# A change to a kernel

A Trainium2 kernel in raw Bass. Each change is traced through the code before it is run; then its result is given, and at the end why.

## The inputs

From the reference program:

~~~python
kernel_name = 'mk_xattn_ffn_d1_seqx_r4_aa7a8a'
~~~

The reference program's inputs, by name, type and shape:

~~~text
x: float32 [4, 512, 512]
ctx_2048: float32 [4, 512, 512]
L0_xattn_ln_w: float32 [512]
L0_xattn_ln_b: float32 [512]
L0_xattn_wq: float32 [2048, 512]
L0_xattn_wq_scale: float32 []
L0_xattn_q_in_scale: float32 [512]
L0_xattn_wqx: float32 [2048, 512]
L0_xattn_wqx_scale: float32 []
L0_xattn_qx_in_scale: float32 [512]
L0_xattn_wk: float32 [1024, 512]
L0_xattn_wk_scale: float32 []
L0_xattn_k_in_scale: float32 [512]
L0_xattn_wv: float32 [1024, 512]
L0_xattn_wv_scale: float32 []
L0_xattn_v_in_scale: float32 [512]
L0_xattn_w_kv_x: float32 [2048, 512]
L0_xattn_qln_w: float32 [128]
L0_xattn_qln_b: float32 [128]
L0_xattn_kln_w: float32 [128]
L0_xattn_kln_b: float32 [128]
L0_xattn_qxln_w: float32 [128]
L0_xattn_qxln_b: float32 [128]
L0_xattn_kxln_w: float32 [128]
L0_xattn_kxln_b: float32 [128]
L0_xattn_wproj: float32 [512, 4096]
L0_xattn_proj_w_scale: float32 []
L0_xattn_proj_in_scale: float32 []
L0_xattn_proj_smooth: float32 [4096]
L0_ffn_wq_gate: int32 [1408, 512]
L0_ffn_s_gate: float32 [1408]
L0_ffn_wq_up: int32 [1408, 512]
L0_ffn_s_up: float32 [1408]
L0_ffn_wq_down: int32 [512, 1408]
L0_ffn_s_down: float32 [512]
~~~

## The kernel

This version passes the check below. Parts that the changes do not touch are left out, as marked.

~~~python
import itertools
from contextlib import ExitStack
import numpy as np
import concourse.bass as bass
from concourse import mybir
F32 = mybir.dt.float32
BF16 = mybir.dt.bfloat16
I16 = mybir.dt.int16
I32 = mybir.dt.int32
ALU = mybir.AluOpType
ACT = mybir.ActivationFunctionType
AX_X = mybir.AxisListType.X
P = 128
B, T, DM = 4, 512, 512
NTOK = B * T
G, D = 8, 128
HPG = 2
NH = G * HPG
CH = DM // P
TT = T // P
HID = 1408
HC = HID // P
SETS = 4
GW = 8 * D
WP_HALF = 2 * NH // 2
HEADS = 2 * HPG
UNITS = HEADS * TT
TILES = 2 * TT
EPS = 1e-5
FP8_MAX = 448.0
EXPONENT = 0x7F80
MIN_BINADE = 2.0 ** -6
KEEP4 = 24.0
MAX_BINADE = 256.0
PP_BUFS = 4
PT_BUFS = 4
FREE = 1
W_FREE = 2
QUANT_STEPS = 4
COLS = {}
# ... lines 41 to 44 left out
NCOLS = sum(n for _, n in COLS.values())
def block_kernel(nc, x, ctx_t, w_group, w_proj, w_gate, w_up, w_down, cols, s_down, out):
    x_tiles = x.rearrange("(b t p) d -> b p t d", b=B, p=P)
    out_tiles = out.rearrange("(b t p) d -> b t p d", b=B, p=P)
    ctx_chunks = ctx_t.rearrange("(c p) t -> p c t", p=P)
    wg_chunks = w_group.rearrange("g (c p) n -> g c p n", p=P)
    heads_dram = nc.dram_tensor("quantised_heads", (B, G, P, HEADS * T), BF16, kind="Internal").ap()
    smooth_dram = nc.dram_tensor("inverse_smooth", (G, HEADS * D), F32, kind="Internal").ap()
    stack = ExitStack()
    with stack:
        def sb(name, shape, dt):
            return stack.enter_context(nc.sbuf_tensor(name, shape, dt))
        def psum(name):
            return stack.enter_context(nc.psum_tensor(name, [P, 512], F32))
        def sem(name):
            return stack.enter_context(nc.semaphore(name))
# ... lines 61 to 67 left out
        w_raw = sb("w_raw", [P, 2 * GW], F32)
# ... lines 69 to 106 left out
        RB = (SETS + 2) * CH * T
        PART, PAR = CH * GW, 2 * CH * GW
        xq, ctx_hi, ctx_lo = [], [], []
        carve = Carve(wide)
        for _ in range(B):
# ... lines 112 to 114 left out
        W_FIRST = B * RB
# ... lines 116 to 124 left out
        x_res = carve([TT, DM], F32)
        wp_high = home(W_FIRST + PAR)([WP_HALF, DM], BF16)
        wgu = home(RB)([CH, 2 * HID], BF16)
        carve = home(2 * RB)
        wd = carve([HC, DM], BF16)
# ... lines 130 to 132 left out
        heads_in = home(3 * RB)([G, HEADS, T], BF16)
# ... lines 134 to 136 left out
        def wp_rows(r, n):
            half, at = divmod(r, WP_HALF)
            return (wp_high if half else wp_low)[:, at:at + n]
        carve = Carve(local)
        carve.at = 2 * 2 * 2 * 3 * T + 2 * 2 * TT * D
# ... lines 142 to 157 left out
        heads_t = carve([HEADS, T], BF16)
# ... lines 159 to 175 left out
        IN_BANKS = [*ps_o, ps_y]
        ps_up = ps_o
        EARLY_BANKS = [*ps_pj, ps_qt]
        OUT_BANKS = [*EARLY_BANKS, ps_s[1]]
        START_BANKS = [*ps_pj, *ps_s]
        def raw(c):
            return w_raw[:, bass.ds((c % 2) * GW, GW)]
# ... lines 183 to 212 left out
        w_ready = sem("w_ready")
        proj_done = sem("proj_done")
# ... lines 215 to 235 left out
        clipped = sem("clipped")
        heads_done = sem("heads_done")
        heads_stored = sem("heads_stored")
        piece_loaded = [sem(f"piece_loaded{i}") for i in range(2)]
        conv_dve = sem("conv_dve")
        conv_act = sem("conv_act")
        heads_piece = [sem(f"heads_piece{i}") for i in range(2)]
        sdown_in = sem("sdown_in")
        heads_back = sem("heads_back")
        x_back = sem("x_back")
# ... lines 246 to 260 left out
        LN_STEPS = 2 * TT
        ACT_FIRST = 2
        CTX_DIRECT = 2
        CTX_SLOTS = (2, 2, 3, 3, 4, 4, 5, 5)
        def ctx_pieces(b):
            return b + 1 if b < CTX_DIRECT else CTX_DIRECT + CH * (b - CTX_DIRECT + 1)
        WP_PIECES = G * HEADS // 2
        GU_PIECES = 2 * CH * 2
        WD_PIECES = -(-HC // 2)
        DVE_PIECES = WP_PIECES + GU_PIECES // 2
        ACT_PIECES = GU_PIECES // 2 + WD_PIECES
        PIECES = DVE_PIECES + ACT_PIECES
        SLOTS = B * UNITS
        GROUP_TILES = B * TILES
        GROUP_HEADS = B * HEADS
        MAX_LAG, EXP_LAG, LO_LAG, TURN_LAG = 1, 1, 1, 3
        PV_LAG, Y_LAG, HEAD_LAG, STORE_LAG = 5, 6, 10, 12
        SQ_LAG, VAR_LAG, QN_LAG = 1, 1, 2
        QT_SLOTS = (10, 12, 14)
        QK_LAG, FULL_LAG, REST_LAG = 0, 1, 3
        QUANT_LAG, QUANT_END_LAG = 6, 9
        SCALE_CUTS = (0, 3, 7)
        PREP = {"sums": (2, 10, 22, 31), "scale0": (6, 14, 26, 38), "scale1": (7, 15, 27, 39),
                "hi": (9, 17, 32, 41), "lo": (11, 19, 35, 43)}
        EARLY_LOADS, HALF_STEP = 2, 2
        LOADS = (48, 56, 16, 24)
        SMOOTH_SLOT = 36
        UNIT_FREE = PV_LAG
        TAIL = 4 + STORE_LAG
        CONVERT_LAG = 2
        HEADS_SLOT = SLOTS - UNITS
        LOAD_SLOTS = [1 + 2 * n for n in range(DVE_PIECES)]
        LOAD_SLOTS += [HEADS_SLOT + G + n for n in range(ACT_PIECES)]
        CONVERT_SLOTS = [slot + CONVERT_LAG for slot in LOAD_SLOTS]
        X_SLOT = HEADS_SLOT - 8
        CLIP_FIRST = HEADS_SLOT + 2
        OUT_FIRST = CLIP_FIRST + 1
        EARLY_TILES, OUT_STEP, DRAIN_STEP = 3, HEADS, 9
        def out_range(slot):
            def done(s):
                if s < OUT_FIRST:
                    return 0
                n = OUT_STEP * (min(s, SLOTS) - OUT_FIRST) + DRAIN_STEP * max(s - SLOTS, 0)
                return min(n, TT * G * HEADS)
            return range(done(slot), done(slot + 1))
        def slots(last):
            return range(SLOTS + (TAIL if last else 0))
        def unit_at(slot, lag, first):
            u = slot - lag
            return [u] if u < SLOTS and (u >= 0 or not first) else []
        def head_at(slot, lag, first):
            u = slot - lag - (TT - 1)
            return [u // TT] if u % TT == 0 and u < SLOTS and (u >= 0 or not first) else []
        def tile_at(slot, lag, first, last):
            k, odd = divmod(slot - lag - 1, 2)
            n = GROUP_TILES - TILES if last else GROUP_TILES
            return [k] if not odd and k < n and (k >= 0 or not first) else []
        def turn_at(slot, lag, first, last):
            n = GROUP_TILES // TT - (2 if last else 0)
            at = [divmod(slot - lag - first_slot, 2 * TT) for first_slot in QT_SLOTS]
            return [(q, j) for j, (q, rest) in enumerate(at) if rest == 0 and q < n and (q >= 0 or not first)]
        def prep_at(slot, step, last):
            return [c for c in range(CH) if PREP[step][c] == slot and not last]
        def tile_place(k):
            return (k // TILES + 1) % 2, k % TILES
        START_TURN = TT + 1
        def pieces_until(b):
            return CH + 2 * b
        def at_start(t):
            return isinstance(t, int) and t < TILES
        HEAD_OF_TURN = (2, 0, 1)
        GROUP_TURNS = 3 * GROUP_TILES // TT
# ... lines 333 to 335 left out
            return rsmooth[:, bass.ds((group_index % 2) * (HEADS * D) + head * D, D)]
        def tile_bank(i, t):
            return START_BANKS[i % len(START_BANKS)] if at_start(t) else ps_pj[i % 2]
        def late_piece(n):
            if n < WP_PIECES:
                src = w_proj.rearrange("(f p) n -> p f n", p=P)[:, 2 * n:2 * n + 2]
                return src, wp_rows(2 * n, 2), 0.0
            n -= WP_PIECES
            if n < GU_PIECES:
                k, c, half = n // (2 * CH), n // 2 % CH, n % 2
                at = half * (HID // 2)
                src = (w_gate, w_up)[k].rearrange("(c p) n -> p c n", p=P)[:, c:c + 1, at:at + HID // 2]
                return src, wgu[:, c:c + 1, k * HID + at:k * HID + at + HID // 2], -128.0
            n -= GU_PIECES
            rows = slice(2 * n, min(2 * n + 2, HC))
            return w_down.rearrange("(c p) n -> p c n", p=P)[:, rows], wd[:, rows], -128.0
        def piece_raw(n, src):
            rows, width = src.shape[1], src.shape[2]
            view = w_raw[:, (n % 2) * GW:(n % 2) * GW + rows * width].bitcast(src.dtype)
            return view.rearrange("p (r w) -> p r w", w=width)
        def home_free(n):
            if n < WP_PIECES:
                return GROUP_TILES * (G - 1) + TILES
            if n < WP_PIECES + GU_PIECES:
                return GROUP_TILES * (G - 1) + 2 * TILES
            return GROUP_TILES * (G - 1) + 3 * TILES
        block = stack.enter_context(nc.Block())
        @block.sync
        def _(sp):
            for first in (w_loaded, heads_stored, *out_stored):
# ... lines 366 to 375 left out
            def load_ctx(b):
                if 1 <= b < CTX_DIRECT:
                    sp.wait_ge(ctx_lo_done, b)
                if b >= CTX_DIRECT:
                    sp.wait_ge(ln_z, b + 1)
                    sp.wait_ge(ctx_loaded, 16 * b)
                sp.dma_start(ctx_in(b), ctx_chunks[:, :, b * T:(b + 1) * T]).then_inc(ctx_loaded, 16)
# ... lines 383 to 392 left out
            sp.dma_start(rsmooth[:, 0:HEADS * D], smooth_dram[0].partition_broadcast(P)).then_inc(smooth_in, 16)
            load_x(3)
            load_weights(3)
            for b in range(1, B):
                load_ctx(b)
            def load_half(n, half):
                if n > CH:
                    sp.wait_ge(w_half[half], 16 * (n - CH))
                sp.wait_ge(w_ready, n - 1 + W_FREE)
                at = slice(half * (GW // 2), (half + 1) * (GW // 2))
                sp.dma_start(raw(n)[:, at], wg_chunks[n // CH, n % CH][:, at]).then_inc(w_half[half], 16)
            for n in range(CH, CH + EARLY_LOADS):
                for half in range(2):
                    load_half(n, half)
            def group(g, first, last):
                for slot in slots(last):
                    for u in unit_at(slot, TURN_LAG, first):
                        sp.wait_ge(plo_done, SLOTS * g + u + 1)
                        sp.sem_inc(waited_sp, 1)
                        if not first or u >= PT_BUFS:
                            sp.wait_ge(pv_done, SLOTS * g + u - PT_BUFS + 1)
                            sp.sem_inc(waited_sp, 1)
                        sp.dma_start_transpose(pt[:, u % PT_BUFS], pp[:, u % PP_BUFS].rearrange("p h t -> p (h t)"))\
                            .then_inc(pt_landed[u % PT_BUFS], 16)
                    for c, half in itertools.product(range(CH), range(2)):
                        n = CH * (g + (2 if c < EARLY_LOADS else 1)) + c
                        if slot == LOADS[c] + HALF_STEP * half and n < CH * G:
                            load_half(n, half)
                    if slot == SMOOTH_SLOT and not last:
                        sp.wait_ge(y_done, SLOTS * g + UNIT_FREE)
                        rows = smooth_dram[bass.ds(g + 1, 1)].rearrange("o n -> (o n)").partition_broadcast(P)
                        sp.dma_start(rsmooth[:, bass.ds(((g + 1) % 2) * (HEADS * D), HEADS * D)], rows).then_inc(smooth_in, 16)
                    for H in head_at(slot, HEAD_LAG, first):
                        sp.wait_ge(heads_done, GROUP_HEADS * g + H + 1)
                        sp.sem_inc(waited_sp, 1)
                        if not first or H >= HEADS:
                            sp.wait_ge(heads_stored, 16 * (GROUP_HEADS * g + H - HEADS + 1 + FREE))
                            sp.sem_inc(waited_sp, 1)
                        sp.dma_start_transpose(heads_t[:, H % HEADS].rearrange("p (q s) -> p q s", s=P), heads_n[:, H % 2])\
                            .then_inc(turned[H % 2], 16)
                    for H in head_at(slot, STORE_LAG, first):
                        sp.wait_ge(turned[H % 2], 16 * GROUP_HEADS // 2 * g + 16 * (H // 2 + 1))
                        sp.wait_ge(heads_stored, 16 * (GROUP_HEADS * g + H + FREE))
                        h = H % HEADS
                        dst = heads_dram[H // HEADS % B, g + H // GROUP_HEADS][:, h * T:(h + 1) * T]
                        sp.dma_start(dst, heads_t[:, h]).then_inc(heads_stored, 16)
# ... lines 439 to 460 left out
        def _(pe):
# ... lines 462 to 529 left out
            def group(g, first, last):
                for slot in slots(last):
                    for u in unit_at(slot, PV_LAG, first):
                        b, cross = u // UNITS, u // TT % HEADS // HPG
                        pe.wait_ge(pt_landed[u % PT_BUFS], 16 * SLOTS // PT_BUFS * g + 16 * (u // PT_BUFS + 1))
                        pe.wait_ge(y_done, SLOTS * g + u - 1 + UNIT_FREE)
                        acc = ps_o[u % 2][:, 0:D + 1]
                        for tc in range(TT):
                            vh, vl = v_hi[:, b % 2, cross, tc, 0:D + 1], v_lo[:, b % 2, cross, tc]
                            ph, pl = pt[:, u % PT_BUFS, tc], pt[:, u % PT_BUFS, TT + tc]
                            mm(acc, ph, vh, start=(tc == 0), stop=False)
                            mm(acc[:, 0:D], ph, vl, start=False, stop=False)
                            last_mm = mm(acc, pl, vh, start=False, stop=(tc == TT - 1))
                        last_mm.then_inc(pv_done, 1)
                    for u in unit_at(slot, 0, first):
                        b, head, qt = u // UNITS, u // TT % HEADS, u % TT
                        cross, hh = head // HPG, head % HPG
                        turns = GROUP_TURNS * g + 3 * (2 * b + cross)
                        if qt == 0:
                            pe.wait_ge(qklo_done, turns + 1)
                            pe.wait_ge(full_done, turns + 2 + hh)
                        if not first or u >= 2:
                            pe.wait_ge(exp_done, SLOTS * g + u - 1)
                        qs = slice(qt * P, (qt + 1) * P)
                        q_h, q_l = qk_hi[:, b % 2, cross, hh, qs], qk_lo[:, b % 2, cross, hh, qs]
                        k_h, k_l = qk_hi[:, b % 2, cross, 2], qk_lo[:, b % 2, cross, 2]
                        mm(ps_s[u % 2][:], q_h, k_h, start=True, stop=False)
                        mm(ps_s[u % 2][:], q_h, k_l, start=False, stop=False)
                        if qt == 0:
                            pe.wait_ge(qklo_done, turns + 2 + hh)
                        mm(ps_s[u % 2][:], q_l, k_h, start=False, stop=True).then_inc(s_done, 1)
                    for q, j in turn_at(slot, 0, first, last):
                        turn_qk(q, j, GROUP_TURNS * g + 3 * (2 + q) + j, GROUP_TILES * g + TT * (3 + q))
                    for n in out_range(slot) if last else ():
                        tt, f = divmod(n, G * HEADS)
                        if n == 0:
                            pe.wait_ge(conv_dve, WP_PIECES)
                            pe.wait_ge(qn_done, GROUP_TILES * G)
                        if tt == 0 and f % HEADS == 0:
                            pe.wait_ge(clipped, f // HEADS + 1)
                        if tt == 2 and f == 0:
                            pe.wait_ge(full_done, GROUP_TURNS * G)
                        if tt == EARLY_TILES and f == 0:
                            pe.wait_ge(exp_done, SLOTS * G)
                        out_matmul(OUT_BANKS[tt], tt, f)
                    k, half = slot // 2, slot % 2
                    if k < (GROUP_TILES - TILES if last else GROUP_TILES):
                        b, i = k // TILES, k % TILES
                        if k == GROUP_TILES - TILES and half == 0:
                            pe.wait_ge(w_ready, CH * g + 2 * CH + W_FREE)
                        if first and b + 1 < B and i == 0 and half == 0:
                            pe.wait_ge(xq_done, pieces_until(b + 1))
                        if first and b + 1 < B and i == TT and half == 1:
                            pe.wait_ge(ctx_lo_done, ctx_pieces(b + 1))
                        project((b + 1) % B, i, half, (g + 1) % 2 if b == B - 1 else g % 2, GROUP_TILES * g + TILES + k)
            for g in range(G):
                group(g, g == 0, g == G - 1)
            def out_projection(b):
                pe.wait_ge(clipped, G + b)
                for tt in range(TT):
                    if tt >= 2:
                        pe.wait_ge(x1_done, TT * b + tt - 1)
                    for f in range(G * HEADS):
                        out_matmul(ps_s[tt % 2], tt, f)
# ... lines 594 to 623 left out
                last.then_inc(down_done, 1)
            for tt in range(TT):
                turn_z(0, tt)
            pe.wait_ge(conv_dve, DVE_PIECES)
            pe.wait_ge(conv_act, ACT_PIECES)
            gate_up(0)
            with pe.Fori(1, B) as b:
                out_projection(b)
                down(b - 1, 0, True)
                down(b - 1, 1, True)
# ... lines 634 to 643 left out
        def _(act):
# ... lines 645 to 671 left out
            def ctx_part(b):
                act.wait_ge(ctx_loaded, 16 * (b + 1))
                a(ctx_hi[b][:], ctx_in(b), ACT.Copy).then_inc(ctx_hi_done, 1)
# ... lines 675 to 696 left out
            def v_part(b, i, t):
                a(v_hi[:, b % 2, i // TT, i % TT, 0:D], tile_bank(i, t)[:, 3 * D:4 * D], ACT.Copy).then_inc(vhi_done, 1)
            def head_norm(i, t, turns):
                act.wait_ge(vlo_done, t + 1)
                act.wait_ge(rstd_done, t + 1)
                if not isinstance(t, int) or t >= TILES:
                    act.wait_ge(qt_done, turns)
                for h in range(3):
                    hs = slice(h * D, (h + 1) * D)
                    last = a(qn[:, i, hs], tile_bank(i, t)[:, hs], ACT.Copy, scale=head_rstd[:, i % 2, h:h + 1])
                last.then_inc(qn_done, 1)
# ... lines 708 to 722 left out
            def qk_part(q, j, n):
                qk_high(q, j, n)
                qk_whole(q, j, n)
            for i in range(TILES):
                squares(i, i)
                v_part(0, i, i)
                if i >= 1:
# ... lines 730 to 735 left out
                    ctx_part(1)
                if i >= START_TURN:
                    qk_part(-2, i - START_TURN, i - START_TURN)
            head_norm(TILES - 1, TILES - 1, 0)
            ctx_part(2)
            for j in range(3):
                qk_part(-1, j, 3 + j)
            ctx_part(3)
            act.wait_ge(xq_done, pieces_until(B - 1))
            act.wait_ge(ctx_lo_done, CTX_DIRECT)
            def load_piece(n):
                if n == 0:
                    act.wait_ge(w_ready, CH * G + W_FREE)
                elif n >= DVE_PIECES + 2:
                    act.wait_ge(conv_act, n - 1 - DVE_PIECES)
                elif n >= 2:
                    act.wait_ge(conv_dve, n - 1)
                src = late_piece(n)[0]
                act.dma_start(piece_raw(n, src), src).then_inc(piece_loaded[n % 2], 16)
            def convert(n):
                src, dst, offset = late_piece(n)
                act.wait_ge(piece_loaded[n % 2], 16 * (n // 2 + 1))
                act.wait_ge(proj_done, home_free(n))
                a(dst, piece_raw(n, src), ACT.Copy, bias=offset).then_inc(conv_act, 1)
            def load_heads(p):
                if p == 0:
                    act.wait_ge(proj_done, GROUP_TILES * G)
                    act.wait_ge(heads_stored, 16 * (GROUP_HEADS * (G - 1) + HEADS + FREE))
                if p >= 2:
                    act.wait_ge(heads_piece[p % 2], 16 * (p // 2))
                act.dma_start(heads_in[:, p].rearrange("p h t -> p (h t)"), heads_dram[0, p]).then_inc(heads_piece[p % 2], 16)
            def group(g, first, last):
                for slot in slots(last):
                    for k in tile_at(slot, SQ_LAG, first, last):
                        b, i = tile_place(k)
                        t = GROUP_TILES * g + TILES + k
                        squares(i, t)
                        v_part(b, i, t)
                    for q, j in turn_at(slot, FULL_LAG, first, last):
                        qk_whole(q, j, GROUP_TURNS * g + 3 * (2 + q) + j)
                    for c in prep_at(slot, "hi", last):
                        if first and c == 0:
                            act.wait_ge(ctx_lo_done, ctx_pieces(2))
                        weight_hi((g + 1) % 2, c, CH * g + CH + c + 1)
                    if last and slot in CONVERT_SLOTS[DVE_PIECES:]:
                        convert(CONVERT_SLOTS.index(slot))
                    for u in unit_at(slot, EXP_LAG, first):
                        act.wait_ge(max_done, SLOTS * g + u + 1)
                        if not first or u >= 2:
                            act.wait_ge(plo_done, SLOTS * g + u - 1)
                        a(p_exp[:, u % 2], ps_s[u % 2][:], ACT.Exp, bias=neg_max[:, u % 4:u % 4 + 1])
                        if not first or u >= PP_BUFS:
                            act.wait_ge(pt_landed[u % PT_BUFS], 16 * SLOTS // PT_BUFS * g + 16 * (u // PT_BUFS))
                        a(pp[:, u % PP_BUFS, 0], ps_s[u % 2][:], ACT.Exp, bias=neg_max[:, u % 4:u % 4 + 1])\
                            .then_inc(exp_done, 1)
                    if last and slot in LOAD_SLOTS:
                        load_piece(LOAD_SLOTS.index(slot))
                    if last and HEADS_SLOT <= slot < HEADS_SLOT + G:
                        load_heads(slot - HEADS_SLOT)
                    if last and slot == X_SLOT:
                        act.wait_ge(proj_done, home_free(0))
                        act.dma_start(x_res[:], x_tiles[0]).then_inc(x_back, 16)
                    for k in tile_at(slot, QN_LAG, first, last):
                        head_norm(tile_place(k)[1], GROUP_TILES * g + TILES + k, GROUP_TURNS * g + 3 * (1 + k // TT))
                    for q, j in turn_at(slot, QK_LAG, first, last):
                        qk_high(q, j, GROUP_TURNS * g + 3 * (2 + q) + j)
# ... lines 802 to 822 left out
        def _(pool):
# ... lines 824 to 840 left out
            def head_power(i, t):
                pool.wait_ge(red_done, t + 1)
                tt_(head_rstd[:, i % 2, 0:3], sq_sum[:, i % 2, 0:3], minus_half[:, 0:3], ALU.pow).then_inc(rstd_done, 1)
# ... lines 844 to 846 left out
                h = HEAD_OF_TURN[j]
                tt_(qk_lo[:, b, cross, h], qk_full[:, (q + j) % 2], qk_hi[:, b, cross, h], ALU.subtract)\
                    .then_inc(qklo_done, 1)
            for i in range(TILES):
                head_power(i, i)
                if i >= START_TURN:
                    qk_rest(-2, i - START_TURN, i - START_TURN)
            for j in range(3):
                qk_rest(-1, j, 3 + j)
            def group(g, first, last):
                for slot in slots(last):
                    for q, j in turn_at(slot, REST_LAG, first, last):
                        qk_rest(q, j, GROUP_TURNS * g + 3 * (2 + q) + j)
                    for u in unit_at(slot, LO_LAG, first):
                        pool.wait_ge(exp_done, SLOTS * g + u + 1)
                        tt_(pp[:, u % PP_BUFS, 1], p_exp[:, u % 2], pp[:, u % PP_BUFS, 0], ALU.subtract)\
                            .then_inc(plo_done, 1)
                    for k in tile_at(slot, VAR_LAG, first, last):
                        head_power(tile_place(k)[1], GROUP_TILES * g + TILES + k)
            for g in range(G):
                group(g, g == 0, g == G - 1)
            with pool.Fori(0, B) as b:
                power(B + b).then_inc(ln_rstd, 1)
# ... lines 870 to 873 left out
        def _(dve):
# ... lines 875 to 1040 left out
            def clip(view):
                v.tensor_scalar(view, view, FP8_MAX, -FP8_MAX, ALU.min, ALU.max).then_inc(clipped, 1)
            def clip_piece(p):
                dve.wait_ge(heads_piece[p % 2], 16 * (p // 2 + 1))
                clip(heads_in[:, p].rearrange("p h t -> p (h t)"))
            def clip_heads(b):
                dve.wait_ge(heads_back, 16 * b)
                clip(heads_in.rearrange("p g h t -> p (g h t)"))
            def convert(n):
                src, dst, offset = late_piece(n)
                dve.wait_ge(piece_loaded[n % 2], 16 * (n // 2 + 1))
                dve.wait_ge(proj_done, home_free(n))
                v.tensor_scalar(dst, piece_raw(n, src), offset, None, ALU.add).then_inc(conv_dve, 1)
            def group(g, first, last):
                for slot in slots(last):
                    for u in unit_at(slot, Y_LAG, first):
                        dve.wait_ge(pv_done, SLOTS * g + u + 1)
                        v.reciprocal(r_sum[:, u % 4:u % 4 + 1], ps_o[u % 2][:, D:D + 1]).then_inc(rsum_done, 1)
                    for u in unit_at(slot, MAX_LAG, first):
                        dve.wait_ge(s_done, SLOTS * g + u + 1)
                        v.tensor_reduce(neg_max[:, u % 4:u % 4 + 1], ps_s[u % 2][:], AX_X, ALU.max, negate=True)\
                            .then_inc(max_done, 1)
                    for u in unit_at(slot, Y_LAG, first):
                        H, qt = u // TT, u % TT
                        dve.wait_ge(rsum_done, SLOTS * g + u + 1)
                        if u % SLOTS == 0:
                            dve.wait_ge(smooth_in, 16 * (g + u // SLOTS + 1))
                        dve.sem_inc(waited_dve, 1)
                        v.scalar_tensor_tensor(y[:, H % 2, qt * D:(qt + 1) * D], ps_o[u % 2][:, 0:D],
                                               r_sum[:, u % 4:u % 4 + 1],
                                               smooth_rows_of(g + H // GROUP_HEADS, H % HEADS), ALU.mult, ALU.mult)\
                            .then_inc(y_done, 1)
                    for n, at in enumerate(CTX_SLOTS if first else ()):
                        if slot == at:
                            ctx_piece(CTX_DIRECT + n // CH, n % CH)
                    for c in prep_at(slot, "sums", last):
                        weight_sums(c, CH * g + CH + c + 1)
                    if last and CLIP_FIRST <= slot < CLIP_FIRST + G:
                        clip_piece(slot - CLIP_FIRST)
                    if last and slot in CONVERT_SLOTS[:DVE_PIECES]:
                        convert(CONVERT_SLOTS.index(slot))
                    for H in head_at(slot, QUANT_END_LAG, first):
                        dve.wait_ge(total_done, GROUP_HEADS * g + H + 1)
                        if not first or H >= 2:
                            dve.wait_ge(turned[H % 2], 16 * GROUP_HEADS // 2 * g + 16 * (H // 2))
                        v.scalar_tensor_tensor(heads_n[:, H % 2], ps_y[:], -KEEP4, summed, ALU.mult, ALU.add)\
                            .then_inc(heads_done, 1)
                    for piece in range(2):
                        for c in prep_at(slot, f"scale{piece}", last):
                            weight_scale(c, piece, CH * g + CH + c + 1)
                    for c in prep_at(slot, "lo", last):
                        weight_lo((g + 1) % 2, c, CH * g + CH + c + 1)
                    for H in head_at(slot, QUANT_LAG, first):
                        dve.wait_ge(y_done, SLOTS * g + TT * (H + 1) + UNIT_FREE)
                        v.tensor_scalar(ps_y[:, T // 2:T].bitcast(I32), y[:, H % 2].bitcast(I32), EXPONENT << 16 | EXPONENT, None,
                                        ALU.bitwise_and).then_inc(binade_done, 1)
                        dve.wait_ge(binade_done, GROUP_HEADS * g + H + 1)
                        v.tensor_scalar(ps_y[:], ps_y[:, T // 2:T].bitcast(BF16), MIN_BINADE, MAX_BINADE, ALU.max, ALU.min).then_inc(mag_done, 1)
                        dve.wait_ge(mag_done, GROUP_HEADS * g + H + 1)
                        v.scalar_tensor_tensor(summed, ps_y[:], KEEP4, y[:, H % 2], ALU.mult, ALU.add).then_inc(total_done, 1)
                    for k in tile_at(slot, VAR_LAG, first, last):
                        head_squares(tile_place(k)[1], GROUP_TILES * g + TILES + k)
                        v_rest(*tile_place(k), GROUP_TILES * g + TILES + k)
            for g in range(G):
                group(g, g == 0, g == G - 1)
            def x1_at(b, tt):
                if isinstance(b, int):
                    at = (b % 2) * TT * DM + tt * DM
                    return x1[:, at:at + DM]
                return x1[:, bass.ds((b % 2) * (TT * DM) + tt * DM, DM)]
            def residual(b, banks):
                dve.wait_ge(x_back, 16 * (b + 1))
                for tt in range(TT):
                    dve.wait_ge(pj_done, TT * b + tt + 1)
                    v.scalar_tensor_tensor(x1_at(b, tt), banks[tt][:], pscale[:, 0:1], x_res[:, tt], ALU.mult, ALU.add)\
# ... lines 1116 to 1163 left out
def kernel(**inputs):
# ... lines 1165 to 1175 left out
    w_proj = xa["wproj"].T.reshape(2 * NH, D, DM)[order].reshape(2 * NH * D, DM)
# ... lines 1177 to 1202 left out
    args = [nc.dram_tensor(n, v.shape, mybir.dt.from_np(v.dtype), kind="ExternalInput").ap() for n, v in arrays.items()]
    out = nc.dram_tensor("out", (NTOK, DM), F32, kind="ExternalOutput").ap()
# ... lines 1205 to 1208 left out
~~~

## The check

Each version is built for the chip and then run in the instruction-level simulator with its race detector on. The run must end, and the outputs must be finite and agree with the reference within bounds. A version can fail by a data race, a semaphore race, a deadlock, NaN or inf, wrong values, a read of memory that it has not written, or a refusal by the build. The simulator fills memory that was never written with NaN and refuses most reads of bytes that still belong to an earlier tile.

## Change 1, to the kernel above

~~~diff
--- before.py
+++ after.py
@@ -49,6 +49,7 @@
     ctx_chunks = ctx_t.rearrange("(c p) t -> p c t", p=P)
     wg_chunks = w_group.rearrange("g (c p) n -> g c p n", p=P)
     heads_dram = nc.dram_tensor("quantised_heads", (B, G, P, HEADS * T), BF16, kind="Internal").ap()
+    packed = nc.dram_tensor("packed_weights", (P, (G * HEADS + HC) * DM + CH * 2 * HID), BF16, kind="Internal").ap()
     smooth_dram = nc.dram_tensor("inverse_smooth", (G, HEADS * D), F32, kind="Internal").ap()
     stack = ExitStack()
     with stack:
@@ -236,9 +237,13 @@
         clipped = sem("clipped")
         heads_done = sem("heads_done")
         heads_stored = sem("heads_stored")
-        piece_loaded = [sem(f"piece_loaded{i}") for i in range(2)]
-        conv_dve = sem("conv_dve")
-        conv_act = sem("conv_act")
+        pre_in = [sem(f"pre_in{i}") for i in range(3)]
+        pre_done = sem("pre_done")
+        pre_out = [sem(f"pre_out{i}") for i in range(3)]
+        pack_in = [sem(f"pack_in{i}") for i in range(2)]
+        pack_done = sem("pack_done")
+        pack_out = [sem(f"pack_out{i}") for i in range(2)]
+        tail_in = [sem(f"tail_in{i}") for i in range(2)]
         heads_piece = [sem(f"heads_piece{i}") for i in range(2)]
         sdown_in = sem("sdown_in")
         heads_back = sem("heads_back")
@@ -264,12 +269,17 @@
         CTX_SLOTS = (2, 2, 3, 3, 4, 4, 5, 5)
         def ctx_pieces(b):
             return b + 1 if b < CTX_DIRECT else CTX_DIRECT + CH * (b - CTX_DIRECT + 1)
+        GU_AT = G * HEADS * DM
+        WD_AT = GU_AT + CH * 2 * HID
         WP_PIECES = G * HEADS // 2
         GU_PIECES = 2 * CH * 2
         WD_PIECES = -(-HC // 2)
-        DVE_PIECES = WP_PIECES + GU_PIECES // 2
-        ACT_PIECES = GU_PIECES // 2 + WD_PIECES
-        PIECES = DVE_PIECES + ACT_PIECES
+        PIECES = WP_PIECES + GU_PIECES + WD_PIECES
+        OPENING_PIECES = [*range(WP_PIECES), PIECES - 1]
+        GROUP_PIECES = [*range(WP_PIECES, PIECES - 1)]
+        PER_GROUP = 3
+        PACK = ((39, 43, 47, 0), (49, 51, 55, 0), (53, 59, 63, 1))
+        PRE_LAST = (0, 2, 4, 6, 8, 10, 12, 14)
         SLOTS = B * UNITS
         GROUP_TILES = B * TILES
         GROUP_HEADS = B * HEADS
@@ -282,27 +292,30 @@
         SCALE_CUTS = (0, 3, 7)
         PREP = {"sums": (2, 10, 22, 31), "scale0": (6, 14, 26, 38), "scale1": (7, 15, 27, 39),
                 "hi": (9, 17, 32, 41), "lo": (11, 19, 35, 43)}
-        EARLY_LOADS, HALF_STEP = 2, 2
-        LOADS = (48, 56, 16, 24)
+        EARLY_LOADS, HALF_STEP = 1, 2
+        LOADS = (58, 2, 16, 24)
         SMOOTH_SLOT = 36
         UNIT_FREE = PV_LAG
         TAIL = 4 + STORE_LAG
-        CONVERT_LAG = 2
-        HEADS_SLOT = SLOTS - UNITS
-        LOAD_SLOTS = [1 + 2 * n for n in range(DVE_PIECES)]
-        LOAD_SLOTS += [HEADS_SLOT + G + n for n in range(ACT_PIECES)]
-        CONVERT_SLOTS = [slot + CONVERT_LAG for slot in LOAD_SLOTS]
-        X_SLOT = HEADS_SLOT - 8
-        CLIP_FIRST = HEADS_SLOT + 2
-        OUT_FIRST = CLIP_FIRST + 1
-        EARLY_TILES, OUT_STEP, DRAIN_STEP = 3, HEADS, 9
-        def out_range(slot):
-            def done(s):
-                if s < OUT_FIRST:
-                    return 0
-                n = OUT_STEP * (min(s, SLOTS) - OUT_FIRST) + DRAIN_STEP * max(s - SLOTS, 0)
-                return min(n, TT * G * HEADS)
-            return range(done(slot), done(slot + 1))
+        HEADS_FIRST, HEADS_PIECES = SLOTS - UNITS + 3, 2 * G
+        CLIP_FIRST = HEADS_FIRST + 1
+        OUT_FIRST = HEADS_FIRST + 2
+        EARLY_TILES, OUT_PAIR, DRAIN_STEP, THIRD_LAG = 3, HEADS // 2, 16, 4
+        TAIL_SLOTS = [0, 1, 3, 4, 6, 7, 9, 10, 12, 13, 15, 16, 18, 19, 21, 22]
+        TAIL_SLOTS += [24, 25, 27, 28, 30, 31, 33, 34, 36, 37, 39, 40, 42, 43, 45]
+        TAIL_SLOTS += [SLOTS + 6 + n for n in range(WD_PIECES)]
+        X_FIRST = WP_PIECES + CH * 2 * HID // GW
+        X_DONE = X_FIRST + TT
+        def out_list(slot):
+            p = slot - OUT_FIRST
+            if p < 0:
+                return []
+            if p < HEADS_PIECES:
+                pairs = [(tt, OUT_PAIR * p + i) for tt in range(2) for i in range(OUT_PAIR)]
+                late = [max(q - THIRD_LAG, 0) * G * HEADS // (HEADS_PIECES - THIRD_LAG) for q in (p, p + 1)]
+                return pairs + [(2, f) for f in range(*late)]
+            at = DRAIN_STEP * (p - HEADS_PIECES)
+            return [(EARLY_TILES, f) for f in range(at, min(at + DRAIN_STEP, G * HEADS))]
         def slots(last):
             return range(SLOTS + (TAIL if last else 0))
         def unit_at(slot, lag, first):
@@ -336,29 +349,51 @@
             return rsmooth[:, bass.ds((group_index % 2) * (HEADS * D) + head * D, D)]
         def tile_bank(i, t):
             return START_BANKS[i % len(START_BANKS)] if at_start(t) else ps_pj[i % 2]
-        def late_piece(n):
+        def pre_buffer(i):
+            if i == 0:
+                return heads_t.rearrange("p h t -> p (h t)")
+            return w_raw[:, (i - 1) * GW:i * GW].bitcast(BF16)
+        def weight_piece(n):
             if n < WP_PIECES:
-                src = w_proj.rearrange("(f p) n -> p f n", p=P)[:, 2 * n:2 * n + 2]
-                return src, wp_rows(2 * n, 2), 0.0
+                return w_proj.rearrange("(f p) n -> p f n", p=P)[:, 2 * n:2 * n + 2], GW * n, 0.0
             n -= WP_PIECES
             if n < GU_PIECES:
                 k, c, half = n // (2 * CH), n // 2 % CH, n % 2
                 at = half * (HID // 2)
                 src = (w_gate, w_up)[k].rearrange("(c p) n -> p c n", p=P)[:, c:c + 1, at:at + HID // 2]
-                return src, wgu[:, c:c + 1, k * HID + at:k * HID + at + HID // 2], -128.0
+                return src, GU_AT + c * 2 * HID + k * HID + at, -128.0
             n -= GU_PIECES
-            rows = slice(2 * n, min(2 * n + 2, HC))
-            return w_down.rearrange("(c p) n -> p c n", p=P)[:, rows], wd[:, rows], -128.0
-        def piece_raw(n, src):
-            rows, width = src.shape[1], src.shape[2]
-            view = w_raw[:, (n % 2) * GW:(n % 2) * GW + rows * width].bitcast(src.dtype)
-            return view.rearrange("p (r w) -> p r w", w=width)
+            return w_down.rearrange("(c p) n -> p c n", p=P)[:, 2 * n:min(2 * n + 2, HC)], WD_AT + GW * n, -128.0
+        def piece_size(n):
+            src = weight_piece(n)[0]
+            return src.shape[1] * src.shape[2]
+        def piece_raw(n, buffer):
+            src = weight_piece(n)[0]
+            view = buffer[:, 0:2 * piece_size(n)].bitcast(src.dtype)
+            return view.rearrange("p (r w) -> p r w", w=src.shape[2])
+        def tail_piece(n):
+            if n < WP_PIECES:
+                r = (2 * n + WP_HALF) % (2 * WP_HALF)
+                return packed[:, r * DM:r * DM + GW], wp_rows(r, 2).rearrange("p r n -> p (r n)")
+            n -= WP_PIECES
+            if n < X_FIRST - WP_PIECES:
+                return packed[:, GU_AT + GW * n:GU_AT + GW * (n + 1)], wgu.rearrange("p c n -> p (c n)")[:, GW * n:GW * (n + 1)]
+            n -= X_FIRST - WP_PIECES
+            if n < TT:
+                return x_tiles[0][:, n], x_res[:, n]
+            at = GW * (n - TT)
+            end = min(at + GW, HC * DM)
+            return packed[:, WD_AT + at:WD_AT + end], wd.rearrange("p c n -> p (c n)")[:, at:end]
         def home_free(n):
-            if n < WP_PIECES:
+            if n < WP_PIECES // 2:
+                return GROUP_TILES * (G - 1)
+            if n < WP_PIECES or X_FIRST <= n < X_DONE:
                 return GROUP_TILES * (G - 1) + TILES
-            if n < WP_PIECES + GU_PIECES:
+            if n < X_FIRST:
                 return GROUP_TILES * (G - 1) + 2 * TILES
             return GROUP_TILES * (G - 1) + 3 * TILES
+        def tail_waits(n):
+            return [(tail_in[0], 16 * ((n + 1) // 2)), (tail_in[1], 16 * (n // 2))]
         block = stack.enter_context(nc.Block())
         @block.sync
         def _(sp):
@@ -393,17 +428,77 @@
             sp.dma_start(rsmooth[:, 0:HEADS * D], smooth_dram[0].partition_broadcast(P)).then_inc(smooth_in, 16)
             load_x(3)
             load_weights(3)
-            for b in range(1, B):
-                load_ctx(b)
+            def pre_load(i):
+                n = OPENING_PIECES[i]
+                if 1 <= i < 3:
+                    sp.wait_ge(w_ready, i + 2 + W_FREE)
+                if i >= 3:
+                    sp.wait_ge(pre_out[i % 3], 16 * (i // 3))
+                sp.dma_start(piece_raw(n, pre_buffer(i % 3)), weight_piece(n)[0]).then_inc(pre_in[i % 3], 16)
+            def pre_store(i):
+                n = OPENING_PIECES[i]
+                at = weight_piece(n)[1]
+                sp.wait_ge(pre_done, i + 1)
+                sp.dma_start(packed[:, at:at + piece_size(n)], pre_buffer(i % 3)[:, 0:piece_size(n)]).then_inc(pre_out[i % 3], 16)
+            pre_load(0)
+            load_ctx(1)
+            pre_load(1)
+            load_ctx(2)
+            pre_load(2)
+            for i in range(len(OPENING_PIECES)):
+                pre_store(i)
+                if 3 <= i + 2 < len(OPENING_PIECES):
+                    pre_load(i + 2)
+                if i == 4:
+                    load_ctx(3)
+            for i in range(len(OPENING_PIECES) - 3, len(OPENING_PIECES)):
+                sp.wait_ge(pre_out[i % 3], 16 * (i // 3 + 1))
             def load_half(n, half):
                 if n > CH:
                     sp.wait_ge(w_half[half], 16 * (n - CH))
                 sp.wait_ge(w_ready, n - 1 + W_FREE)
+                stored = n // CH - 1
+                if n % CH == 0 and stored >= 1:
+                    sp.wait_ge(pack_out[0], 16 * 2 * stored)
+                if n % CH == 1 and stored >= 1:
+                    sp.wait_ge(pack_out[1], 16 * stored)
                 at = slice(half * (GW // 2), (half + 1) * (GW // 2))
                 sp.dma_start(raw(n)[:, at], wg_chunks[n // CH, n % CH][:, at]).then_inc(w_half[half], 16)
             for n in range(CH, CH + EARLY_LOADS):
                 for half in range(2):
                     load_half(n, half)
+            def pack_load(g, j):
+                n, i = GROUP_PIECES[PER_GROUP * g + j], PACK[j][3]
+                if j == 0:
+                    sp.wait_ge(w_ready, CH * (g + 1) + 3 + W_FREE)
+                elif j == 1:
+                    sp.wait_ge(pack_out[0], 16 * (2 * g + 1))
+                else:
+                    sp.wait_ge(w_ready, CH * (g + 1) + 4 + W_FREE)
+                sp.dma_start(piece_raw(n, pre_buffer(1 + i)), weight_piece(n)[0]).then_inc(pack_in[i], 16)
+            def pack_store(g, j):
+                n, i = GROUP_PIECES[PER_GROUP * g + j], PACK[j][3]
+                at = weight_piece(n)[1]
+                sp.wait_ge(pack_done, PER_GROUP * g + j + 1)
+                sp.dma_start(packed[:, at:at + piece_size(n)], pre_buffer(1 + i)[:, 0:piece_size(n)]).then_inc(pack_out[i], 16)
+            def tail_load(n):
+                src, dst = tail_piece(n)
+                if n == 0:
+                    sp.wait_ge(pack_out[0], 16 * 2 * (G - 1))
+                    sp.wait_ge(pack_out[1], 16 * (G - 1))
+                sp.wait_ge(proj_done, home_free(n))
+                if n >= 2:
+                    sp.wait_ge(tail_in[n % 2], 16 * (n // 2))
+                sp.dma_start(dst, src).then_inc(tail_in[n % 2], 16)
+            def load_heads(p):
+                if p == 0:
+                    sp.wait_ge(proj_done, GROUP_TILES * G)
+                    sp.wait_ge(heads_stored, 16 * (GROUP_HEADS * (G - 1) + HEADS + FREE))
+                if p >= 2:
+                    sp.wait_ge(heads_piece[p % 2], 16 * (p // 2))
+                h = p % 2 * OUT_PAIR
+                sp.dma_start(heads_in[:, p // 2, h:h + OUT_PAIR].rearrange("p h t -> p (h t)"),
+                             heads_dram[0, p // 2][:, h * T:(h + OUT_PAIR) * T]).then_inc(heads_piece[p % 2], 16)
             def group(g, first, last):
                 for slot in slots(last):
                     for u in unit_at(slot, TURN_LAG, first):
@@ -418,6 +513,15 @@
                         n = CH * (g + (2 if c < EARLY_LOADS else 1)) + c
                         if slot == LOADS[c] + HALF_STEP * half and n < CH * G:
                             load_half(n, half)
+                    for j, (load_slot, _, store_slot, _) in enumerate(PACK if not last else ()):
+                        if slot == load_slot:
+                            pack_load(g, j)
+                        if slot == store_slot:
+                            pack_store(g, j)
+                    if last and slot in TAIL_SLOTS:
+                        tail_load(TAIL_SLOTS.index(slot))
+                    if last and HEADS_FIRST <= slot < HEADS_FIRST + HEADS_PIECES:
+                        load_heads(slot - HEADS_FIRST)
                     if slot == SMOOTH_SLOT and not last:
                         sp.wait_ge(y_done, SLOTS * g + UNIT_FREE)
                         rows = smooth_dram[bass.ds(g + 1, 1)].rearrange("o n -> (o n)").partition_broadcast(P)
@@ -560,15 +664,15 @@
                         mm(ps_s[u % 2][:], q_l, k_h, start=False, stop=True).then_inc(s_done, 1)
                     for q, j in turn_at(slot, 0, first, last):
                         turn_qk(q, j, GROUP_TURNS * g + 3 * (2 + q) + j, GROUP_TILES * g + TT * (3 + q))
-                    for n in out_range(slot) if last else ():
-                        tt, f = divmod(n, G * HEADS)
-                        if n == 0:
-                            pe.wait_ge(conv_dve, WP_PIECES)
+                    for tt, f in out_list(slot) if last else ():
+                        if tt == 0 and f == 0:
+                            for landed, count in tail_waits(WP_PIECES):
+                                pe.wait_ge(landed, count)
                             pe.wait_ge(qn_done, GROUP_TILES * G)
-                        if tt == 0 and f % HEADS == 0:
-                            pe.wait_ge(clipped, f // HEADS + 1)
                         if tt == 2 and f == 0:
                             pe.wait_ge(full_done, GROUP_TURNS * G)
+                        if tt == 0 and f % OUT_PAIR == 0:
+                            pe.wait_ge(clipped, f // OUT_PAIR + 1)
                         if tt == EARLY_TILES and f == 0:
                             pe.wait_ge(exp_done, SLOTS * G)
                         out_matmul(OUT_BANKS[tt], tt, f)
@@ -585,7 +689,7 @@
             for g in range(G):
                 group(g, g == 0, g == G - 1)
             def out_projection(b):
-                pe.wait_ge(clipped, G + b)
+                pe.wait_ge(clipped, HEADS_PIECES + b)
                 for tt in range(TT):
                     if tt >= 2:
                         pe.wait_ge(x1_done, TT * b + tt - 1)
@@ -624,9 +728,11 @@
                 last.then_inc(down_done, 1)
             for tt in range(TT):
                 turn_z(0, tt)
-            pe.wait_ge(conv_dve, DVE_PIECES)
-            pe.wait_ge(conv_act, ACT_PIECES)
+            for landed, count in tail_waits(X_FIRST):
+                pe.wait_ge(landed, count)
             gate_up(0)
+            for landed, count in tail_waits(X_DONE + WD_PIECES):
+                pe.wait_ge(landed, count)
             with pe.Fori(1, B) as b:
                 out_projection(b)
                 down(b - 1, 0, True)
@@ -723,6 +829,12 @@
             def qk_part(q, j, n):
                 qk_high(q, j, n)
                 qk_whole(q, j, n)
+            def pack(i):
+                n = OPENING_PIECES[i]
+                act.wait_ge(pre_in[i % 3], 16 * (i // 3 + 1))
+                src, _, offset = weight_piece(n)
+                a(pre_buffer(i % 3)[:, 0:piece_size(n)].rearrange("p (r w) -> p r w", w=src.shape[2]),
+                  piece_raw(n, pre_buffer(i % 3)), ACT.Copy, bias=offset).then_inc(pre_done, 1)
             for i in range(TILES):
                 squares(i, i)
                 v_part(0, i, i)
@@ -736,34 +848,17 @@
                     ctx_part(1)
                 if i >= START_TURN:
                     qk_part(-2, i - START_TURN, i - START_TURN)
+                for n in range(max(2 * i - 1, 0), 2 * i + 1):
+                    pack(n)
             head_norm(TILES - 1, TILES - 1, 0)
             ctx_part(2)
+            for n in range(2 * TILES - 1, len(OPENING_PIECES)):
+                pack(n)
             for j in range(3):
                 qk_part(-1, j, 3 + j)
             ctx_part(3)
             act.wait_ge(xq_done, pieces_until(B - 1))
             act.wait_ge(ctx_lo_done, CTX_DIRECT)
-            def load_piece(n):
-                if n == 0:
-                    act.wait_ge(w_ready, CH * G + W_FREE)
-                elif n >= DVE_PIECES + 2:
-                    act.wait_ge(conv_act, n - 1 - DVE_PIECES)
-                elif n >= 2:
-                    act.wait_ge(conv_dve, n - 1)
-                src = late_piece(n)[0]
-                act.dma_start(piece_raw(n, src), src).then_inc(piece_loaded[n % 2], 16)
-            def convert(n):
-                src, dst, offset = late_piece(n)
-                act.wait_ge(piece_loaded[n % 2], 16 * (n // 2 + 1))
-                act.wait_ge(proj_done, home_free(n))
-                a(dst, piece_raw(n, src), ACT.Copy, bias=offset).then_inc(conv_act, 1)
-            def load_heads(p):
-                if p == 0:
-                    act.wait_ge(proj_done, GROUP_TILES * G)
-                    act.wait_ge(heads_stored, 16 * (GROUP_HEADS * (G - 1) + HEADS + FREE))
-                if p >= 2:
-                    act.wait_ge(heads_piece[p % 2], 16 * (p // 2))
-                act.dma_start(heads_in[:, p].rearrange("p h t -> p (h t)"), heads_dram[0, p]).then_inc(heads_piece[p % 2], 16)
             def group(g, first, last):
                 for slot in slots(last):
                     for k in tile_at(slot, SQ_LAG, first, last):
@@ -777,8 +872,6 @@
                         if first and c == 0:
                             act.wait_ge(ctx_lo_done, ctx_pieces(2))
                         weight_hi((g + 1) % 2, c, CH * g + CH + c + 1)
-                    if last and slot in CONVERT_SLOTS[DVE_PIECES:]:
-                        convert(CONVERT_SLOTS.index(slot))
                     for u in unit_at(slot, EXP_LAG, first):
                         act.wait_ge(max_done, SLOTS * g + u + 1)
                         if not first or u >= 2:
@@ -788,13 +881,6 @@
                             act.wait_ge(pt_landed[u % PT_BUFS], 16 * SLOTS // PT_BUFS * g + 16 * (u // PT_BUFS))
                         a(pp[:, u % PP_BUFS, 0], ps_s[u % 2][:], ACT.Exp, bias=neg_max[:, u % 4:u % 4 + 1])\
                             .then_inc(exp_done, 1)
-                    if last and slot in LOAD_SLOTS:
-                        load_piece(LOAD_SLOTS.index(slot))
-                    if last and HEADS_SLOT <= slot < HEADS_SLOT + G:
-                        load_heads(slot - HEADS_SLOT)
-                    if last and slot == X_SLOT:
-                        act.wait_ge(proj_done, home_free(0))
-                        act.dma_start(x_res[:], x_tiles[0]).then_inc(x_back, 16)
                     for k in tile_at(slot, QN_LAG, first, last):
                         head_norm(tile_place(k)[1], GROUP_TILES * g + TILES + k, GROUP_TURNS * g + 3 * (1 + k // TT))
                     for q, j in turn_at(slot, QK_LAG, first, last):
@@ -847,6 +933,12 @@
                 h = HEAD_OF_TURN[j]
                 tt_(qk_lo[:, b, cross, h], qk_full[:, (q + j) % 2], qk_hi[:, b, cross, h], ALU.subtract)\
                     .then_inc(qklo_done, 1)
+            def pack(g, j):
+                n, i = GROUP_PIECES[PER_GROUP * g + j], PACK[j][3]
+                pool.wait_ge(pack_in[i], 16 * (2 * g + j + 1 if i == 0 else g + 1))
+                src, _, offset = weight_piece(n)
+                nc.gpsimd.tensor_scalar(pre_buffer(1 + i)[:, 0:piece_size(n)].rearrange("p (r w) -> p r w", w=src.shape[2]),
+                                        piece_raw(n, pre_buffer(1 + i)), offset, None, ALU.add).then_inc(pack_done, 1)
             for i in range(TILES):
                 head_power(i, i)
                 if i >= START_TURN:
@@ -863,6 +955,9 @@
                             .then_inc(plo_done, 1)
                     for k in tile_at(slot, VAR_LAG, first, last):
                         head_power(tile_place(k)[1], GROUP_TILES * g + TILES + k)
+                    for j, (_, pack_slot, _, _) in enumerate(PACK if not last else ()):
+                        if slot == pack_slot:
+                            pack(g, j)
             for g in range(G):
                 group(g, g == 0, g == G - 1)
             with pool.Fori(0, B) as b:
@@ -1042,15 +1137,11 @@
                 v.tensor_scalar(view, view, FP8_MAX, -FP8_MAX, ALU.min, ALU.max).then_inc(clipped, 1)
             def clip_piece(p):
                 dve.wait_ge(heads_piece[p % 2], 16 * (p // 2 + 1))
-                clip(heads_in[:, p].rearrange("p h t -> p (h t)"))
+                h = p % 2 * OUT_PAIR
+                clip(heads_in[:, p // 2, h:h + OUT_PAIR].rearrange("p h t -> p (h t)"))
             def clip_heads(b):
                 dve.wait_ge(heads_back, 16 * b)
                 clip(heads_in.rearrange("p g h t -> p (g h t)"))
-            def convert(n):
-                src, dst, offset = late_piece(n)
-                dve.wait_ge(piece_loaded[n % 2], 16 * (n // 2 + 1))
-                dve.wait_ge(proj_done, home_free(n))
-                v.tensor_scalar(dst, piece_raw(n, src), offset, None, ALU.add).then_inc(conv_dve, 1)
             def group(g, first, last):
                 for slot in slots(last):
                     for u in unit_at(slot, Y_LAG, first):
@@ -1075,10 +1166,8 @@
                             ctx_piece(CTX_DIRECT + n // CH, n % CH)
                     for c in prep_at(slot, "sums", last):
                         weight_sums(c, CH * g + CH + c + 1)
-                    if last and CLIP_FIRST <= slot < CLIP_FIRST + G:
+                    if last and CLIP_FIRST <= slot < CLIP_FIRST + HEADS_PIECES:
                         clip_piece(slot - CLIP_FIRST)
-                    if last and slot in CONVERT_SLOTS[:DVE_PIECES]:
-                        convert(CONVERT_SLOTS.index(slot))
                     for H in head_at(slot, QUANT_END_LAG, first):
                         dve.wait_ge(total_done, GROUP_HEADS * g + H + 1)
                         if not first or H >= 2:
@@ -1109,7 +1198,11 @@
                     return x1[:, at:at + DM]
                 return x1[:, bass.ds((b % 2) * (TT * DM) + tt * DM, DM)]
             def residual(b, banks):
-                dve.wait_ge(x_back, 16 * (b + 1))
+                if isinstance(b, int) and b == 0:
+                    for landed, count in tail_waits(X_DONE):
+                        dve.wait_ge(landed, count)
+                else:
+                    dve.wait_ge(x_back, 16 * b)
                 for tt in range(TT):
                     dve.wait_ge(pj_done, TT * b + tt + 1)
                     v.scalar_tensor_tensor(x1_at(b, tt), banks[tt][:], pscale[:, 0:1], x_res[:, tt], ALU.mult, ALU.add)\
~~~

### Trace

1. Hunks in order.
- New DRAM tensor `packed`; new semaphores `pre_*`, `pack_*`, `tail_in`; `piece_loaded`, `conv_dve`, `conv_act` go.
- Constants: 17 `OPENING_PIECES`, 21 `GROUP_PIECES`, `PACK`, `LOADS`, `TAIL_SLOTS`, `out_list`.
- Helpers `pre_buffer` (`heads_t`, two halves of `w_raw`), `weight_piece`, `tail_piece`, `home_free`, `tail_waits`.
- SP: opening load/store chain, packing per group, tail loads, 16 head pieces.
- PE: output tiles 0, 1, 2 interleaved in `ps_pj`, `ps_qt`; new waits.
- ACT: opening `pack`; its late DMAs and conversions go. Pool: `pack` per group. DVE: half-size clips, conversions go, `residual` waits change.

2. Shapes. `WP_PIECES` = 16, `GU_PIECES` = 16, `WD_PIECES` = 6, `PIECES` = 38. Opening takes 0..15 and 37; the groups take 16..36, which is 3 x 7. `packed` is 43*512 + 11264 = 33280 wide; `GU_AT` = 16384, `WD_AT` = 27648, and the last down piece ends at 27648 + 5120 + 512 = 33280. Gate/up piece offset `c*2816 + k*1408 + half*704` is the flat layout of `wgu`. Every column is written once. SBUF does not grow.

3. Is the bitcast sized right? `buffer[:, 0:2 * piece_size(n)]` in BF16 is 4 bytes per element. The removed `piece_raw` also took one F32 word per source element, so the sources are 4-byte. The largest piece is 1024*4 = 4096 bytes; `heads_t` is 4*512*2 = 4096 and a `w_raw` half is 4096. It fits.

4. In-place narrowing: element i is read at bytes 4i..4i+3 and written at 2i..2i+1. An ascending stream never overwrites an unread element. It is done by ACT in the opening and by Pool in the groups, not by VectorE in a two-port mode, where the Trainium skill (VectorE page) warns that an overlapping single-source operation breaks. Each Q7 core has its own partitions. Both operands are in SBUF, so Pool is legal.

5. Opening chain. `pre_load(1)` waits `w_ready` 3+2 = 5, so chunks 0 to 2 are done and half 0 is free; `pre_load(2)` waits 6, half 1 free. `pre_load(3)` follows `pre_store(1)` and waits `pre_out[0]` 16, the store of piece 0. Last: `pre_load(16)` after `pre_store(14)` waits `pre_out[1]` 16*5 = 80, the store of index 13. ACT packs 0, then 1,2, and so on to 13,14 at i=7, then 15,16. The closing waits are `pre_out[2]` 80, `pre_out[0]` 96, `pre_out[1]` 96: buffer counts 5, 6, 6. These agree, and SP reaches the first group load and the head transposes only afterwards.

6. Can the opening block? `load_ctx(2)` waits `ln_z` 3 and stands before `pre_load(2)`, while ACT asks for pack 2 in tile 1. If the third normalisation depended on a later ACT tile, a cycle would close. The increments of `ln_z` and the ACT lines of that loop are partly left out (`layer_norm`, `normalise`, `ln_apply`). Likewise `load_ctx(3)` after `pre_store(4)` needs `ln_z` 4. No printed line makes either cycle; this remains a risk. Whether early scratch shares bytes with `heads_t` also cannot be read from the left-out carving lines.

7. Group packing, half 0. In group g, `pack_load(g,0)` at slot 39 waits `w_ready` 4(g+1)+3+2: chunk c=2 done. Pool packs at 43, SP stores at 47 after `pack_done` 3g+1. `pack_load(g,1)` at 49 waits `pack_out[0]` 16*(2g+1), Pool 51 waits `pack_in[0]` 16*(2g+2), store 55. Slot 58 then loads chunk n=4(g+2) with `stored` = g+1 and waits 32(g+1): both stores landed. For g=0 that is 32, for g=5 it is 192; g=6 gives n=32 and no load.

8. Half 1. `pack_load(g,2)` at 53 waits all four chunks, Pool 59, store 63. Slot 2 of the next group loads chunk n%4=1 and waits `pack_out[1]` 16*stored: group 1 waits 16, group 6 waits 96. With `EARLY_LOADS` 1 the opening loads only n=4; n=5 goes at slot 2 of group 0, waits `w_half` 16 and feeds sums at slot 10. SP slots always lead their consumers: Pool 43 needs SP 39, SP 47 needs Pool 43, so no cycle.

9. Tail. 16+15+6 = 37 slots for 16 weight pieces, 11 of `wgu` (11264/1024), 4 of x and 6 of `wd`; the last slot is 75, under 80. At n=0 SP waits `pack_out[0]` 224 and `pack_out[1]` 112, the full 14 and 7 stores, and it already waited on `pre_out`; DRAM reads are ordered by completion. `tail_in[n%2]` is waited before n-2's successor is issued, so each semaphore has one DMA in flight, as the skill's DMA page asks. `tail_waits`: 16 gives 128/128, 27 gives 224/208, 31 gives 256/240, 37 gives 304/288. All exact.

10. Is `home_free(0)` = 224 too early for `wp_high`? Rows start at (0+16)%32 = 16, the high half. The starting code converted this half at slots 19 to 33 behind a wait for 232, while group 7's projections run to slot 47. So it cannot be group 7's weights. `heads_in` spills 8 KiB past batch 3's 24 KiB into `W_FIRST`, and waits 256, which fits group 7's weights there. The other parity is group 6's, whose tiles end at 223. 224 is therefore right. The low half and x wait 232, `wgu` 240, `wd` 248.

11. Head pieces. Loads at SP slots 51..66, clips at DVE 52..67, PE at 53..68. `load_heads(0)` waits `proj_done` 256 and 117*16 on `heads_stored`; H=3 of group 7 is stored at slot 27. Piece p has heads h, h+1 with h = 0 or 2, and PE waits `clipped` p+1 before f=2p. Batches after that wait 16+b.

12. PSUM. Tiles 0 and 1 start after `qn_done` 256, so both `ps_pj` banks are drained. Tile 2 is in `ps_qt` after `full_done` 96. Its range is 0..1 at p=4, 26..28 at p=14 and 29..31 at p=15, never past the clipped 2p+2. Three open accumulation groups are in three banks, so one group's `first_mm` does not clear another's bits. Tiles 0, 1, 2 finish in order at p=15; tile 3 takes 16 and 16 at slots 69 and 70 after `exp_done` 512. `out_matmul` is left out but is called with the same arguments.

13. `residual`: batch 0 waits `tail_in` 256/240, all of `x_res`; later batches wait `x_back` 16*b, matching the removal of ACT's one load. PE waits 27 pieces before `gate_up(0)` and all 37 before the loop with `down`. No visible use of the removed semaphores is left.

14. Weighing: the printed counts, ranges and byte homes all close. The riskiest new access is the direct DMA into `wp_high` at slot 0 of the last group, closed by `sp.wait_ge(proj_done, home_free(n))` with 224. What remains is the unseen opening: a hang through `ln_z`, or a race on `heads_t`. The forecast is a pass.

Verdict before the run: it passes the check (chance of passing: 69 in 100).

### Result

The version passed the check. It also gave the right result on a Trainium2 chip.

## Why change 1 passed

A near version deadlocked:

~~~text
DeadlockException: Deadlock detected!
simulate(): machine quiescent with 20 timeline(s) still parked — deadlock:
  core 0 I-20576: parked on SemWait { wait: SyncWait { sync_type: semaphore, id: 141, ant_name: Some("full_done"), wait_mode: sem_ge_imm, wait_value: Some(192), wait_reg: None }, receive_overhead_ns: 12 }
  core 0 I-27903: parked on SemWait { wait: SyncWait { sync_type: semaphore, id: 140, ant_name: Some("qt_done"), wait_mode: sem_ge_imm, wait_value: Some(192), wait_reg: None }, receive_overhead_ns: 8 }
[cut]
~~~

From that version to this one:

~~~diff
--- before.py
+++ after.py
@@ -301,5 +301,5 @@
         CLIP_FIRST = HEADS_FIRST + 1
         OUT_FIRST = HEADS_FIRST + 2
-        EARLY_TILES, OUT_PAIR, DRAIN_STEP = 3, HEADS // 2, 16
+        EARLY_TILES, OUT_PAIR, DRAIN_STEP, THIRD_LAG = 3, HEADS // 2, 16, 4
         TAIL_SLOTS = [0, 1, 3, 4, 6, 7, 9, 10, 12, 13, 15, 16, 18, 19, 21, 22]
         TAIL_SLOTS += [24, 25, 27, 28, 30, 31, 33, 34, 36, 37, 39, 40, 42, 43, 45]
@@ -312,5 +312,7 @@
                 return []
             if p < HEADS_PIECES:
-                return [(tt, OUT_PAIR * p + i) for tt in range(EARLY_TILES) for i in range(OUT_PAIR)]
+                pairs = [(tt, OUT_PAIR * p + i) for tt in range(2) for i in range(OUT_PAIR)]
+                late = [max(q - THIRD_LAG, 0) * G * HEADS // (HEADS_PIECES - THIRD_LAG) for q in (p, p + 1)]
+                return pairs + [(2, f) for f in range(*late)]
             at = DRAIN_STEP * (p - HEADS_PIECES)
             return [(EARLY_TILES, f) for f in range(at, min(at + DRAIN_STEP, G * HEADS))]
@@ -668,4 +670,5 @@
                                 pe.wait_ge(landed, count)
                             pe.wait_ge(qn_done, GROUP_TILES * G)
+                        if tt == 2 and f == 0:
                             pe.wait_ge(full_done, GROUP_TURNS * G)
                         if tt == 0 and f % OUT_PAIR == 0:
~~~

The easiest place to break is output tile 2. It accumulates in `ps_qt`, and it must start after the last key/query turn has passed through.

That turn is number 24*7 + 3*7 + 2 = 191. Its `full_done` increment makes 24*8 = 192. `turn_at` with lag 0 puts its PE part at slot 14 + 40 = 54, and ACT's `qk_whole` follows at slot 55.

`OUT_FIRST` is 53. The near version took tile 2 from p = 0 and waited for `full_done` 192 together with `qn_done`, before any output matmul. PE therefore stood at slot 53, ahead of its own turn at slot 54. The message fits: one timeline is parked on `full_done` 192 (likely PE), another on `qt_done` 192 (likely ACT, waiting for that unissued turn; its wait lies in left-out lines). `full_done` 192 is also the count for the last head at slot 60, but PE would not get that far.

Here `THIRD_LAG` 4 gives tile 2 its first matmuls at p = 4, slot 57, and the full wait stands under `if tt == 2 and f == 0:`. Tiles 0 and 1 use only `ps_pj`, and of these two counts they wait only for `qn_done` 256. The rule comes from the code: one engine's program cannot wait for a count that its own later instruction feeds.

The trace in hindsight. The forecast was right, though the risk that sank the near version was only brushed. Step 12 is the relevant one. It found tile 2's start at p = 4 and its separate wait, but never set these against the last turn at slot 54.

Step 12 is false in "after `full_done` 96": `GROUP_TURNS` is 24 and `G` is 8, so the count is 192. The other counts hold on recount.

The pass settles step 6's doubts for this build: neither the `ln_z` waits nor `heads_t` reuse broke the opening, though those lines are left out. Step 10 inferred the place of group 7's weights from the starting code, with `w_at` left out; the result agrees. Step 12 also relied on left-out `out_matmul`.

To carry over. When output matmuls are moved forward between an engine's other slots, compute the slot of the last instruction on that same engine which feeds each new wait's count, and check that the wait comes after it.
